# A change to a kernel

A Trainium2 kernel in raw Bass. Each change is traced through the code before it is run; then its result is given, and at the end why.

## The inputs

From the reference program:

~~~python
kernel_name = 'mk_sandwich_d1_jaxref_r8_baf5f8'
~~~

The reference program's inputs, by name, type and shape:

~~~text
L0_attn_x: float32 [4, 1024, 128]
L0_attn_w_qkv: float32 [384, 128]
L0_attn_w_out: float32 [128, 128]
L0_attn_sorf_signs: float32 [16, 4, 3, 64]
L0_attn_sorf_scales: float32 [16, 4, 64]
L0_ffn_gate_w: float32 [8, 128]
L0_ffn_gate_b: float32 [8]
L0_ffn_w1: float32 [8, 128, 512]
L0_ffn_b1: float32 [8, 512]
L0_ffn_w2: float32 [8, 512, 128]
L0_ffn_b2: float32 [8, 128]
~~~

## The kernel

This version passes the check below. Parts that the changes do not touch are left out, as marked.

~~~python
from contextlib import ExitStack
import numpy as np
import concourse.bass as bass
from concourse import mybir
F32 = mybir.dt.float32
F16 = mybir.dt.float16
I32 = mybir.dt.int32
U32 = mybir.dt.uint32
ALU = mybir.AluOpType
ACT = mybir.ActivationFunctionType
AX = mybir.AxisListType
P = 128
NC, L, E = 4, 1024, 128
NT = L // P
CH = 4
NH, D, M = 16, 8, 32
HG = P // M
NG = NH // HG
W = HG * (D + 1)
SP_ = 64
HALF = D // 2
# ... lines 22 to 24 left out
HC = HID // P
N = NC * L
TT = N // P
NB = 71
NBA = 24
NBB = NB - NBA
TA = TT // 2
assert NBA <= -(-(N - NX * (P - 1)) // P) and NBB >= (2 * N - NBA * P + NX * (P - 1)) // P
LN_EPS = 1e-5
DEN_EPS = 1e-6
CHUNKS = TT // CH
UN = 8
XR = 16
TQ = TT // 4
# ... lines 39 to 41 left out
ROUNDS = -(-NB // UN)
# ... lines 43 to 46 left out
def sandwich_kernel(nc, x, wqk, wv, wo, sgn1, sgn2, sgn3, scl, gate_w, gate_b, w1, b1, w2, b2,
                    had, hadp, hmask, smask, cost, sint, out):
    x_d = x.rearrange("(t p) e -> p t e", p=P)
    out_d = out.rearrange("(t p) e -> p t e", p=P)
    xn_d = nc.dram_tensor("xn_rows", (N, E), F32, kind="Internal").ap()
    y_d = nc.dram_tensor("y_rows", (2 * N + UN * P, E), F32, kind="Internal").ap()
# ... lines 53 to 55 left out
    with ExitStack() as ctx:
        def sb(name, shape, dt=F32):
            return ctx.enter_context(nc.sbuf_tensor(name, shape, dt))
        def sem(name):
            return ctx.enter_context(nc.semaphore(name))
        bank = [ctx.enter_context(nc.psum_tensor(f"bank{i}", [P, 512], F32)) for i in range(8)]
        T_BANK, V_BANK, Z_BANK, S_BANK = bank[0], bank[1], bank[2], bank[3]
        QK_BANK, PHI_BANK = bank[4:6], bank[6:8]
        RT_BANK = V_BANK, QK_BANK[0], V_BANK, QK_BANK[1]
        x_sb = sb("x_sb", [P, TT, E])
        x2_sb = x_sb
        logit = sb("logit", [P, TT, NX])
        eq_all = sb("eq_all", [P, TT, NH])
        ident = sb("ident", [P, P])
        ident16 = sb("ident16", [P, P], F16)
        wqk_sb, wv_sb, wo_sb = sb("wqk_sb", [P, 2 * E]), sb("wv_sb", [P, E]), sb("wo_sb", [P, E])
        gw_sb, gb_sb = sb("gw_sb", [P, NX]), sb("gb_sb", [P, NX])
        cos_sb, sin_sb = sb("cos_sb", [P, NT, HALF]), sb("sin_sb", [P, NT, 2, E // 2])
        sorf = sb("sorf", [P, NG, HG * M], F16)
        mhalf = sb("mhalf", [P, CH])
# ... lines 76 to 88 left out
        xn = sb("xn", [P, NT, E])
# ... lines 90 to 97 left out
        v_sb = sb("v_sb", [P, NT, E])
        vext = sb("vext", [P, NT, NG * W])
        qT, kT = sb("qT", [P, NG, L], F16), sb("kT", [P, NG, L], F16)
# ... lines 101 to 103 left out
        att = sb("att", [P, NT, E])
        attT = sb("attT", [P, 2, 512])
        zst, zmv = sb("zst", [P, 2, CH, 6]), sb("zmv", [P, 2, CH, 2])
        zvp, zr = sb("zvp", [P, 2, CH]), sb("zr", [P, 2, CH])
        z_sb = sb("z_sb", [P, 2, CH, E])
        yst, ymv = sb("yst", [P, 2, CH, 6]), sb("ymv", [P, 2, CH, 2])
        yvp, yr = sb("yvp", [P, 2, CH]), sb("yr", [P, 2, CH])
        xn2 = sb("xn2", [P, 2, CH, E])
        x2T = sb("x2T", [P, 2, 512])
        w1_sb, w2_sb = sb("w1_sb", [P, NX, HID]), sb("w2_sb", [P, NX, HC, E])
        w1c = sb("w1c", [P, 2, HID])
        b1_sb, b1T = sb("b1_sb", [NX * HC, P]), sb("b1T", [P, NX * HC])
        b2_all = sb("b2_all", [P, NX, E])
        rows = kphi[:, :, :].rearrange("p t f -> p (t f)")
        prob, expo = (rows[:, TT * NX * i:TT * NX * (i + 1)] for i in range(12, 14))
        tokens = lambda a: a.rearrange("p (t e) -> p t e", e=NX)
        experts = lambda a: a.rearrange("p (e t) -> p e t", e=NX)
        red = sb("red", [P, 6, TT])
        gates = sb("gates", [P, 2, TT])
        mask16, cum16 = sb("mask16", [P, NX, TT], F16), sb("cum16", [P, NX, TT], F16)
        tri16, ones16 = sb("tri16", [P, P], F16), sb("ones16", [P, P], F16)
        tie, steps128, fresh = sb("tie", [P, NX]), sb("steps128", [P, TT + 1]), sb("fresh", [P, NX * TT])
        fresh_a = sb("fresh_a", [P, NX * TA])
        mask_a, cum_a = sb("mask_a", [P, NX, TA], F16), sb("cum_a", [P, NX, TA], F16)
        count, nblk, bend, ones8 = (sb(n, [P, NX]) for n in ("count", "nblk", "bend", "ones8"))
        thr_a, bend_a, shift, limit = (sb(n, [P, NX]) for n in ("thr_a", "bend_a", "shift", "limit"))
        slots, slot_i = sb("slots", [P, 2, TT]), sb("slot_i", [P, 2, TT], I32)
        blk_i, row_i = sb("blk_i", [P, 2, TT], I32), sb("row_i", [P, 2, TT], I32)
        blk, row = sb("blk", [P, 2, TT]), sb("row", [P, 2, TT])
        iota_r, iota_b = sb("iota_r", [P, P], F16), sb("iota_b", [P, NBB], F16)
        iota_bf = sb("iota_bf", [1, NBB])
        place_of = sb("place_of", [P, TA])
        spare = sb("spare", [P, -(-NBB // UN) * UN])
        hot_r = rot4[:, :, :, :, :, :].rearrange("p t a g s x -> p (t a g s x)")\
            .rearrange("p (k t r) -> p k t r", k=2, r=P)
        hot = kT[:, :, :].rearrange("p g l -> p (g l)")
        hot_a = hot[:, 0:2 * TA * NBA].rearrange("p (k t b) -> p k t b", k=2, b=NBA)
        hot_b = hot[:, 2 * TA * NBA:2 * TA * NBA + 2 * TT * NBB].rearrange("p (k t b) -> p k t b", k=2, b=NBB)
# ... lines 142 to 145 left out
        idx = sb("idx", [P, 2, NB], U32)
# ... lines 147 to 152 left out
        xg = rope_sb[:, :, :].rearrange("p a f -> p (a f)").rearrange("p (n e) -> p n e", e=E)
        xgT = carve(XT, E)
        hid, y_sb = carve(2, HID), carve(UN, E)
        XG_BANK, H_BANK, Y_BANK = (bank[1], bank[0]), bank[4:6], bank[6:8]
        IDX_A, IDX_B = bank[1], bank[2]
        RANK_A, RANK_C, RANK_B = (b[:, 0:n * NX].rearrange("p (e t) -> p t e", e=NX)
                                  for b, n in ((bank[4], TA), (bank[3], TA + TQ), (bank[3], TT)))
        TOTAL_A, TOTAL_B = bank[4][:, TA * NX:TA * NX + NX], bank[3][:, TT * NX:TT * NX + NX]
        class Part:
            def __init__(self, first, tiles, at):
                self.ts, self.tiles = slice(first, first + tiles), tiles
                self.lg, self.red = logit[:, self.ts, :], red[:, :, self.ts]
                part = [at[:, tiles * NX * i:tiles * NX * (i + 1)] for i in range(5)]
                self.hit, self.cand, self.one1, self.one2, self.prob2 = part
                self.pair = at[:, 0:2 * tiles * NX].rearrange("p (k t e) -> p k t e", k=2, e=NX)
                self.ones = at[:, 2 * tiles * NX:4 * tiles * NX].rearrange("p (k t e) -> p k t e", k=2, e=NX)
        xn_flat = xn[:, :, :].rearrange("p t e -> p (t e)")
        part_a = Part(0, TA, xn_flat)
        part_c, part_d = Part(TA, TQ, rows), Part(TA + TQ, TQ, rows[:, 5 * TQ * NX:])
        slot_a, over_a = (xn_flat[:, TA * NX * i:TA * NX * i + TA * NX] for i in (5, 6))
        slot_b, over_b = (rows[:, TT * NX * i:TT * NX * (i + 1)] for i in range(3, 5))
        y1 = rows.rearrange("p (t e) -> p t e", e=E)
# ... lines 175 to 187 stand in the diff
            "ln1_var", "ln1_rstd", "xn_ready", "xt_done", "xt_copied", "qk_done", "v_done", "rope_read", "rh_ready", "rl_ready", "slot_zero",
            "rot_ready", "sq_done", "nrm_ready", "e_ready", "v_copied", "vext_ready",
            "rt_done", "rt_copied", "pk_done", "ek_done", "s_done", "s_ready", "pq_done", "eq_done",
            "nu_done", "nu_read", "at_done", "at_copied", "z_done", "z_read", "z_var",
            "z_rstd", "x2_ready", "y_var", "y_rstd", "xn2_ready",
            "x2t_done", "x2t_copied", "lg_done", "lg_read", "xn_st0", "xn_st1")}
        S = type("Sems", (), s)
        block = ctx.enter_context(nc.Block())
        def logit_bank(c, h):
            if isinstance(c, int) and c == NC - 1:
# ... lines 198 to 216 left out
        def _(sp):
            sp.dma_start(x_sb[:, 0:NT, :], x_d[:, 0:NT, :]).then_inc(S.x_first, 16)
            sp.dma_start(wqk_sb[:, :], wqk).then_inc(S.ld_proj, 16)
            sp.dma_start(wv_sb[:, :], wv).then_inc(S.ld_proj, 16)
            for dst, src in ((had_sb[:, :], had), (hadp_sb[:, :], hadp), (s2_sb[:, :], sgn2),
                             (s3_sb[:, :], sgn3), (s1_sb[:, :], sgn1.to_broadcast([SP_, P])),
                             (hm_sb[:, :], hmask), (scl_sb[:, :], scl.to_broadcast([P, NH * M]))):
                sp.dma_start(dst, src).then_inc(S.ld_set, 16)
            sp.dma_start(cos_sb[:, :, :], cost).then_inc(S.ld_cos, 16)
            sp.dma_start(sin_sb[:, :, :, :], sint).then_inc(S.ld_sin, 16)
            sp.dma_start(x_sb[:, NT:, :], x_d[:, NT:, :]).then_inc(S.x_rest, 16)
            for dst, src in ((wo_sb[:, :], wo), (sm_sb[:, :], smask), (gw_sb[:, :], gate_w),
                             (gb_sb[:, :], gate_b.to_broadcast([P, NX]))):
                sp.dma_start(dst, src).then_inc(S.ld_gate, 16)
            sp.dma_start(b1_sb[:, :], b1.rearrange("e (c m) -> (e c) m", m=P)).then_inc(S.ld_b, 16)
            sp.dma_start(b2_all[:, :, :].rearrange("p x o -> p (x o)"),
                         b2.rearrange("x o -> (x o)").unsqueeze(0).to_broadcast([P, NX * E])).then_inc(S.ld_b, 16)
            sp.dma_start(w1_sb[:, :, :], w1.rearrange("x p f -> p x f")).then_inc(S.ld_w, 16)
            sp.dma_start(w2_sb[:, :, :, :], w2.rearrange("x (c p) o -> p x c o", p=P)).then_inc(S.ld_w, 16)
            def store(c, h):
                sp.wait_ge(S.xn2_ready, 2 * c + h + 1)
                at = NT * (c % 2) + CH * h
                sp.dma_start(xn_v[c // 2, :, at:at + CH, :], xn2[:, h, :, :])\
# ... lines 240 to 245 left out
                step(c, c > 0, c < NC, c < NC - 1)
            for i in range(UN):
                sp.wait_ge(s[f"s_land{i}"], 16 * len(range(i, NB, UN)))
            def load(k, q):
                at = CH * (k % (CHUNKS // 2))
                for half, dst in enumerate((y1, y2)):
                    sp.dma_start(dst[:, CH * k:CH * k + CH, :], y_v[half][2 * k // CHUNKS, :, at:at + CH, :])\
                        .then_inc(S.y_ld1 if q else S.y_ld0, 16)
            for k in range(CHUNKS):
# ... lines 255 to 264 stand in the diff
            def settle(ins):
                ins.then_inc(S.pool_own, 1)
                own[0] += 1
                pool.wait_ge(S.pool_own, own[0])
            settle(pool.memset(ident[:, :], 0.0))
            settle(pool.affine_select(out=ident[:, :], in_=ident[:, :], compare_op=ALU.not_equal, fill=1.0,
                                      base=0, pattern=[[-1, P]], channel_multiplier=1))
            settle(pool.memset(mhalf[:, :], -0.5))
            pool.memset(s_sb[:, :], 0.0)
            pool.tensor_copy(ident16[:, :], ident[:, :]).then_inc(S.pool_const, 1)
            pool.memset(rot4[:, :, :, :, SLOTS - 1, :].rearrange("p t a g x -> p (t a g) x"), 0.0)\
                .then_inc(S.slot_zero, 1)
            def route_constants():
# ... lines 278 to 283 left out
                settle(pool.memset(ebp[:, :, :], 0.0))
                pool.affine_select(out=tri16[:, :], in_=tri16[:, :], compare_op=ALU.is_gt, fill=0.0,
                                   base=1, pattern=[[-1, P]], channel_multiplier=1)
                for t, tiles in ((fresh, TT), (fresh_a, TA)):
                    pool.affine_select(out=t[:, :], in_=t[:, :], compare_op=ALU.not_equal, fill=0.0,
                                       base=0, pattern=[[0, NX], [1, tiles]], channel_multiplier=0)
                for t, pattern, b, m in (
                        (tie, [[-1, NX]], NX, 0), (steps128, [[P, TT + 1]], 0, 0), (iota_r, [[1, P]], 0, 0),
                        (iota_b, [[1, NBB]], 0, 0), (iota_bf, [[1, NBB]], 0, 0), (place_of, [[1, TA]], 1, TA),
# ... lines 293 to 296 left out
            def power(src, dst, h, have, value, done):
                pool.wait_ge(have, value)
                pool.tensor_tensor(dst[:, h, :], src[:, h, :], mhalf[:, :], ALU.pow).then_inc(done, 1)
            def scale_z(c, h):
                power(zvp, zr, h, S.z_var, 2 * c + h + 1, S.z_rstd)
                pool.wait_ge(S.z_rstd, 2 * c + h + 1)
                pool.tensor_tensor(zb[:, h, :], zm[:, h, :], zr[:, h, :], ALU.mult).then_inc(S.z_bias, 1)
            def scale_y(c, h):
                power(yvp, yr, h, S.y_var, 2 * c + h + 1, S.y_rstd)
                pool.wait_ge(S.y_rstd, 2 * c + h + 1)
                pool.tensor_tensor(yb[:, h, :], ym[:, h, :], yr[:, h, :], ALU.mult).then_inc(S.y_bias, 1)
            def add_rotated(c, p):
# ... lines 309 to 311 left out
                for h in range(2):
                    src = slice(h * E // 2, h * E // 2 + E // 2)
                    ins = pool.tensor_tensor(
# ... lines 315 to 318 left out
                        .rearrange("p a (g x) -> p a g x", g=NG), ALU.add)
# ... lines 320 to 325 left out
            def add_x(c, h):
                pool.wait_ge(S.z_read, 2 * c + h + 1)
                pool.tensor_tensor(x2_sb[:, bass.ds(NT * c + CH * h, CH), :],
                                   x_sb[:, bass.ds(NT * c + CH * h, CH), :], z_sb[:, h, :, :],
                                   ALU.add).then_inc(S.x2_ready, 1)
            def scale_v(c, h):
                pool.wait_ge(S.e_ready, 2 * c + h + 1)
                pool.wait_ge(S.v_copied, 2 * c + h + 1)
                ts = slice(CH * h, CH * h + CH)
                pool.tensor_tensor(
                    vext[:, ts, :].rearrange("p t (h d) -> p (t h) d", d=D + 1)[:, :, 0:D],
                    v_sb[:, ts, :].rearrange("p t (h d) -> p (t h) d", d=D),
                    bc(ek[:, ts, :].rearrange("p t h -> p (t h)"), 2, D),
                    ALU.mult).then_inc(S.vext_ready, 1)
            def step(c, prev, cur, nxt):
                if prev:
                    power(zvp, zr, 0, S.z_var, 2 * c - 1, S.z_rstd)
# ... lines 343 to 347 left out
                if prev:
                    add_x(c - 1, 0)
                    power(yvp, yr, 0, S.y_var, 2 * c - 1, S.y_rstd)
                    power(zvp, zr, 1, S.z_var, 2 * c, S.z_rstd)
# ... lines 352 to 359 left out
                if prev:
                    power(yvp, yr, 1, S.y_var, 2 * c, S.y_rstd)
# ... lines 362 to 375 left out
            with pool.Fori(1, NC - 1) as c:
                step(c, True, True, True)
            last = NC - 1
            power(zvp, zr, 0, S.z_var, 2 * last - 1, S.z_rstd)
# ... lines 380 to 383 left out
            def gather(n):
# ... lines 385 to 387 left out
                pool.indirect_dma_start(
                    out=xg[:, k, :], out_offset=None, in_=xn_d[0:N // 2, :] if n < NBA else xn_d,
                    in_offset=bass.IndirectOffsetOnAxis(ap=idx[:, 0, n:n + 1], axis=0)).then_inc(s[f"g_land{k}"], 16)
            def scatter(n):
                k = n % UN
                pool.wait_ge(S.y_ready, n + 1)
                pool.indirect_dma_start(
                    out=y_d, out_offset=bass.IndirectOffsetOnAxis(ap=idx[:, 1, n:n + 1], axis=0),
# ... lines 396 to 403 left out
                scatter(n)
                gather(XR + n)
            for n in range(NBA - XR, NBA - 2):
                scatter(n)
            pool.wait_ge(S.xn_st0, 16 * NC)
            pool.wait_ge(S.xn_st1, 16 * NC)
            pool.wait_ge(S.idx_ready, 2)
            ahead = NBA
            for n in range(NBA - 2, NB):
                while ahead < min(NB, 2 * (n - NBA + 3) + NBA, n + XR - 1):
# ... lines 414 to 436 stand in the diff
                act.wait_ge(have, value)
                act.activation(dst, src, ACT.Copy).then_inc(done, 1)
            def features_k(c, t):
                act.wait_ge(S.pk_done, NT * c + t + 1)
                act.activation(kphi[:, t, :], PHI_BANK[t % 2][:, :], ACT.Exp).then_inc(S.ek_done, 1)
            def features_q(c, j):
                act.wait_ge(S.pq_done, 2 * NG * c + j + 1)
                h, g = j // NG, j % NG
                act.activation(qphi[:, g, 512 * h:512 * h + 512], PHI_BANK[j % 2][:, :],
# ... lines 446 to 454 left out
            def rot_high(c, p):
                act.wait_ge(S.rot_ready, 4 * c + p + 1)
                act.activation(rot4[:, 2 * p:2 * p + 2, :, :, 0:SLOTS:2, :].rearrange("p t a g s x -> p (t a g) s x"),
                               bc(rot[:, p % 2, :].rearrange("p (b x) -> p b x", x=2 * GH), 2, 2), ACT.Copy)\
                    .then_inc(S.rh_ready, 1)
            def factors(c, h):
                act.wait_ge(S.nrm_ready, 4 * c + 2 * h + 2)
                ts = slice(CH * h, CH * h + CH)
                act.activation(eq_all[:, bass.ds(NT * c + CH * h, CH), :], nrm[:, ts, 0, :], ACT.Exp, scale=-0.5)
                act.activation(vext[:, ts, :].rearrange("p t (h d) -> p t h d", d=D + 1)[:, :, :, D],
                               nrm[:, ts, 1, :], ACT.Exp, scale=-0.5)
                act.activation(ek[:, ts, :], nrm[:, ts, 1, :], ACT.Exp, scale=-0.5).then_inc(S.e_ready, 1)
            def copy_rot(c, p, q):
                act.wait_ge(S.rt_done, 8 * c + 4 * q + p + 1)
                act.activation((qT if q else kT)[:, :, 2 * P * p:2 * P * p + 2 * P],
                               RT_BANK[p][:, :].bitcast(F16).rearrange("p (g t) -> p g t", g=NG), ACT.Copy)\
# ... lines 471 to 541 left out
            with act.Fori(1, NC - 1) as c:
                step(c, True, True, True)
            def scaled(dst, src, r, b, done):
                for t in range(CH):
                    ins = act.activation(dst[t], src[t], ACT.Identity, scale=r[t], bias=b[t])
                ins.then_inc(done, 1)
            def root(v, sd, h, have, value, done):
                act.wait_ge(have, value)
                act.activation(sd[:, h, :], v[:, h, :], ACT.Sqrt).then_inc(done, 1)
            def z_normalise(c, h, src):
                act.wait_ge(S.x2_ready, 2 * c + h - 1)
                act.wait_ge(S.z_bias, 2 * c + h - 4)
                scaled([z_sb[:, h, t, :] for t in range(CH)], [src[:, E * t:E * t + E] for t in range(CH)],
                       [zr[:, h, t:t + 1] for t in range(CH)], [zb[:, h, t:t + 1] for t in range(CH)], S.z_read)
            def y_normalise(c, h):
                act.wait_ge(S.xn_st1 if h else S.xn_st0, 16 * c)
                act.wait_ge(S.y_bias, 2 * c + h - 3)
                scaled([xn2[:, h, t, :] for t in range(CH)], [x2_sb[:, NT * c + CH * h + t, :] for t in range(CH)],
# ... lines 560 to 580 left out
            root(yvp, ysd, 1, S.y_var, 2 * c, S.y_rstd)
            copy(T_BANK[:, :], attT[:, 1, :], S.at_done, 2 * c + 2, S.at_copied)
            y_normalise(c - 1, 1)
            def first_weight(n):
# ... lines 585 to 587 left out
                act.activation(w1c[:, n % 2, :], w1_sb[:, bass.ds(here, 1), :].rearrange("p o f -> p (o f)"),
                               ACT.Copy).then_inc(S.w1_ready, 1)
                of[n] = here
            def rectify(n):
                act.wait_ge(S.h_done, n + 1)
                for c in range(HC):
                    ins = act.activation(
                        hid[:, n % 2, P * c:P * c + P], H_BANK[n % 2][:, P * c:P * c + P], ACT.Relu,
                        bias=b1T[:, :].rearrange("p (x c) -> p x c", c=HC)[:, bass.ds(of[n], 1), c])
# ... lines 597 to 600 left out
            root(zvp, zsd, 0, S.z_var, 2 * NC - 1, S.z_rstd)
# ... lines 602 to 604 left out
            root(zvp, zsd, 1, S.z_var, 2 * NC, S.z_rstd)
            for n in range(NB):
# ... lines 607 to 609 left out
                if n + 2 < NB and n + 2 != NBA:
# ... lines 611 to 613 left out
                if n == 1:
                    root(yvp, ysd, 0, S.y_var, 2 * NC - 1, S.y_rstd)
                if n == 2:
                    root(yvp, ysd, 1, S.y_var, 2 * NC, S.y_rstd)
                    y_normalise(last, 0)
                if n == 3:
                    y_normalise(last, 1)
                if n == 5:
                    copy(Z_BANK[:, :], x2T[:, 0, :], S.x2t_done, 2 * NC - 1, S.x2t_copied)
                if n == 7:
                    copy(Z_BANK[:, :], x2T[:, 1, :], S.x2t_done, 2 * NC, S.x2t_copied)
# ... lines 625 to 651 stand in the diff
            def transposes(dst, tiles, done):
                for i, src in enumerate(tiles):
                    ins = pe.transpose(dst[:, P * i:P * i + P], src, ident[:, :])
                ins.then_inc(done, 1)
            def x_transposes(c, h):
                pe.wait_ge(S.xn_ready, 2 * c + h + 1)
                transposes(T_BANK if h else V_BANK, [xn[:, CH * h + t, :] for t in range(CH)], S.xt_done)
            def project(c, p):
                pe.wait_ge(S.xt_copied, 2 * c + p // 2 + 1)
                if p >= 2 or not (isinstance(c, int) and c == 0):
                    pe.wait_ge(S.rope_read, 4 * c + p - 1)
                for t in (2 * p, 2 * p + 1):
                    ins = pe.matmul(QK_BANK[p % 2][:, 2 * E * (t % 2):2 * E * (t % 2 + 1)],
                                    xT[:, P * t:P * t + P], wqk_sb[:, :], start=True, stop=True)
                ins.then_inc(S.qk_done, 1)
            def project_v(c, h):
                if h:
                    pe.wait_ge(S.v_copied, 2 * c + 1)
                for t in range(CH):
                    ins = pe.matmul(V_BANK[:, E * t:E * t + E], xT[:, P * (CH * h + t):P * (CH * h + t) + P],
                                    wv_sb[:, :], start=True, stop=True)
                ins.then_inc(S.v_done, 1)
            def rot_transposes(c, p, q):
                dst = RT_BANK[p][:, :].bitcast(F16)
                for g in range(NG):
                    for t in range(2):
                        at = 2 * P * g + P * t
                        ins = pe.transpose(dst[:, at:at + P],
# ... lines 680 to 682 left out
            def phi_k(c, t):
                for g in range(NG):
                    ins = pe.matmul(PHI_BANK[t % 2][:, P * g:P * g + P], kT[:, g, P * t:P * t + P], sorf[:, g, :],
                                    start=True, stop=True, skip_group_check=True)
                ins.then_inc(S.pk_done, 1)
            def sums(c, t):
# ... lines 689 to 695 left out
                for g in range(NG):
                    ins = pe.matmul(S_BANK[:, W * g:W * g + W], kphi[:, t, P * g:P * g + P],
                                    vext[:, t, W * g:W * g + W], start=(t == 0 and g == 0), stop=(t == NT - 1),
                                    skip_group_check=True)
                if t == NT - 1:
                    ins.then_inc(S.s_done, 1)
            def phi_q(c, j):
# ... lines 703 to 707 left out
                pe.matmul(PHI_BANK[j % 2][:, :], sorf[:, g, :], qT[:, g, 512 * h:512 * h + 512],
# ... lines 709 to 726 left out
            def out_project(c, h, dst=Z_BANK):
                pe.wait_ge(S.at_copied, 2 * c + h + 1)
                for t in range(CH):
                    ins = pe.matmul(dst[:, E * t:E * t + E], attT[:, h, P * t:P * t + P], wo_sb[:, :],
# ... lines 731 to 736 left out
            def third_transform():
                pe.wait_ge(S.u_ready, 2)
                for g in range(NG):
                    ins = pe.matmul(PHI_BANK[1][:, M * g:M * g + M],
                                    u3[:, g, :, :, :].rearrange("p s h x -> p (s h x)"),
                                    had_sb[:, 0:M], start=True, stop=True, skip_group_check=True)
# ... lines 743 to 752 left out
            def rank(n, mask, cum, tiles, ranks, totals=None):
# ... lines 754 to 756 left out
                pe.matmul(dst, tri16[:, :], mask[:, :, 0:tiles], start=True, stop=False, skip_group_check=True)
                ins = pe.matmul(dst, ones16[:, :], cum[:, :, 0:tiles], start=False, stop=True, skip_group_check=True)
# ... lines 759 to 761 left out
            def place_a(k, h):
                pe.wait_ge(S.hot_ready, 2 * k + h + 1)
                for t in range(TQ * h, TQ * h + TQ):
                    ins = pe.matmul(IDX_A[:, NBA * k:NBA * k + NBA], hot_r[:, k, t, :], hot_a[:, k, t, :],
                                    start=(k + t == 0), stop=False, skip_group_check=True)
                ins.then_inc(S.placed, 1)
            def place_b(k, h):
                pe.wait_ge(S.hot_ready, 6 + 2 * k + h + 1)
                c = 2 * k + h
                for t in range(TA * h, TA * h + TA):
                    ins = pe.matmul(IDX_B[:, NBB * c:NBB * c + NBB], hot_r[:, k, t, :], hot_b[:, k, t, :],
                                    start=(k + t == 0), stop=False, skip_group_check=True)
# ... lines 774 to 873 left out
            def last_step(c):
                for t in range(NT):
# ... lines 876 to 893 left out
                    if t == 5:
                        pe.wait_ge(S.rt_copied, 8 * c + 6)
                        rank(1, mask_a, cum_a, TA, RANK_A, TOTAL_A)
# ... lines 897 to 920 left out
            def gather_transpose(n):
# ... lines 922 to 924 left out
                pe.transpose(XG_BANK[n % 2][:, 0:E], xg[:, n % XR, :], ident[:, :]).then_inc(S.xg_done, 1)
# ... lines 926 to 932 left out
            def output(n):
                pe.wait_ge(S.hid_ready, n + 1)
                if n >= 2:
                    pe.wait_ge(S.y_ready, n - 1)
                e = of.pop(n)
                for c in range(HC):
                    ins = pe.matmul(Y_BANK[n % 2][:, 0:E], hid[:, n % 2, P * c:P * c + P],
                                    w2_sb[:, bass.ds(e, 1), c, :].rearrange("p o f -> p (o f)"),
                                    start=(c == 0), stop=(c == HC - 1), skip_group_check=True)
                    if c == 0 and n + 1 != NBA and n + 1 < NB:
                        of[n + 1] = expert(n + 1)
                ins.then_inc(S.y_done, 1)
            def block_step(n):
# ... lines 946 to 949 left out
                if n + 2 < NB and not NBA <= n + 2 < NBA + 2:
# ... lines 951 to 957 left out
            pe.transpose(T_BANK[:, 0:NX * HC], b1_sb[:, :], ident[0:NX * HC, 0:NX * HC]).then_inc(S.b1_done, 1)
            pe.wait_ge(S.sorf_ready, 1)
            step(0, False, True, True)
            with pe.Fori(1, NC - 1) as c:
# ... lines 962 to 970 left out
            for n in range(NBA):
# ... lines 972 to 978 left out
                if n == 6:
                    pe.wait_ge(S.z_read, 2 * NC)
                    rank(2, mask16, cum16, TA + TQ, RANK_C)
# ... lines 982 to 989 left out
                if 19 <= n <= 21:
                    place_b((n - 19) // 2, (n - 19) % 2)
                if n == 12:
                    rank(3, mask16, cum16, TT, RANK_B, TOTAL_B)
            place_b(1, 1)
            output(NBA - 1)
            gather_transpose(NBA)
            gather_transpose(NBA + 1)
            of[NBA] = expert(NBA)
# ... lines 999 to 1004 stand in the diff
            base = [0]
            def mark(ins):
                ins.then_inc(S.dve_done, 1)
                done[0] += 1
            def settle():
                dve.wait_ge(S.dve_done, base[0] + done[0])
            def statistics(tiles, st, m, v, h, ready, minus_mean=None):
                for t, src in enumerate(tiles):
                    ins = dve.bn_stats(st[:, h, t, :], src)
                mark(ins)
                settle()
                if minus_mean is None:
                    dve.tensor_copy(carrier[:, 0:1], mhalf[:, 0:1])
                for t in range(CH):
                    ins = dve.bn_aggr(m[:, h, t, :], st[:, h, t, :])
                mark(ins)
                settle()
                if minus_mean is not None:
                    dve.tensor_scalar(minus_mean[:, h, :], m[:, h, :, 0], -1.0, None, ALU.mult)
                dve.tensor_scalar(v[:, h, :], m[:, h, :, 1], LN_EPS, None, ALU.add).then_inc(ready, 1)
            def normalise(dst, src, m, r, h, finished):
                for t in range(CH):
                    ins = dve.tensor_scalar(dst[t], src[t], m[:, h, t, 0:1], r[:, h, t:t + 1],
                                            ALU.subtract, ALU.mult)
                ins.then_inc(finished, 1)
            def x_tiles(c, h):
                return [x_sb[:, bass.ds(NT * c + CH * h + t, 1), :].rearrange("p o e -> p (o e)")
                        for t in range(CH)]
            def rope(c, p):
# ... lines 1034 to 1039 left out
                dve.tensor_tensor(rc[:, p % 2, :].rearrange("p (t r i) -> p t r i", t=2, i=HALF),
                                  qk[:, :].rearrange("p (t r i) -> p t r i", t=2, i=HALF),
                                  bc(cos_sb[:, 2 * p:2 * p + 2, :], 2, 2 * E // HALF), ALU.mult)
                for h in range(2):
                    dst, src = (b.rearrange("p (t a h f) -> p t a h f", t=2, a=2, h=2)[:, :, :, k]
                                for b, k in ((rs_[:, p % 2, :], h), (qk[:, :], 1 - h)))
                    ins = dve.tensor_tensor(dst, src, bc(sin_sb[:, 2 * p:2 * p + 2, h, :], 2, 2), ALU.mult)
                ins.then_inc(S.rope_read, 1)
            def squares(c, p):
                dve.wait_ge(S.sq_done, 4 * c + p + 1)
                dve.tensor_reduce(
                    nrm[:, 2 * p:2 * p + 2, :, :].rearrange("p t a (g h) -> p (t a g) h", g=NG),
                    sq[:, p % 2, :].rearrange("p (b s h i) -> p b h s i", s=2, h=HG, i=HALF),
                    AX.XY, ALU.add).then_inc(S.nrm_ready, 1)
            def mask_sums(c):
                dve.wait_ge(S.s_done, c + 1)
                dve.tensor_tensor(s_sb[:, :].rearrange("p (g w) -> p g w", g=NG)[:, :, 0:W],
                                  S_BANK[:, 0:NG * W].rearrange("p (g w) -> p g w", g=NG),
                                  bc(sm_sb[:, :], 1, NG), ALU.mult).then_inc(S.s_ready, 1)
            def divide(c, n):
                dve.wait_ge(S.nu_done, 4 * c + n + 1)
                nu = PHI_BANK[n % 2][:, 0:2 * NG * W].rearrange("p (t h d) -> p t h d", t=2, d=D + 1)
                eqs = eq_all[:, bass.ds(NT * c + 2 * n, 2), :]
                d0, d1, d2, d3 = (den[:, n % 2, k, :, :] for k in range(4))
                mark(dve.scalar_tensor_tensor(out=d0, in0=nu[:, :, :, D], scalar=1.0 / M, in1=eqs,
                                              op0=ALU.mult, op1=ALU.mult))
                settle()
                mark(dve.tensor_scalar(d1, d0, DEN_EPS, None, ALU.max))
                settle()
                mark(dve.reciprocal(d2, d1))
                settle()
                mark(dve.scalar_tensor_tensor(out=d3, in0=d2, scalar=1.0 / M, in1=eqs,
                                              op0=ALU.mult, op1=ALU.mult))
                settle()
                dve.tensor_tensor(
                    att[:, 2 * n:2 * n + 2, :].rearrange("p t (h d) -> p (t h) d", d=D),
                    nu.rearrange("p t h d -> p (t h) d")[:, :, 0:D],
                    bc(d3.rearrange("p t h -> p (t h)"), 2, D), ALU.mult).then_inc(S.nu_read, 1)
            def z_statistics(c, h, src=Z_BANK, minus_mean=None):
                dve.wait_ge(S.z_done, 2 * c + h + 1)
                statistics([src[:, E * t:E * t + E] for t in range(CH)], zst, zmv, zvp, h, S.z_var, minus_mean)
            def z_normalise(c, h, src=Z_BANK):
                dve.wait_ge(S.z_rstd, 2 * c + h + 1)
                normalise([z_sb[:, h, t, :] for t in range(CH)], [src[:, E * t:E * t + E] for t in range(CH)],
                          zmv, zr, h, S.z_read)
            def x2_tiles(c, h):
                return [x2_sb[:, bass.ds(NT * c + CH * h + t, 1), :].rearrange("p o e -> p (o e)")
                        for t in range(CH)]
            def y_statistics(c, h, minus_mean=None):
                dve.wait_ge(S.x2_ready, 2 * c + h + 1)
                statistics(x2_tiles(c, h), yst, ymv, yvp, h, S.y_var, minus_mean)
            def y_normalise(c, h):
# ... lines 1092 to 1094 left out
                normalise([xn2[:, h, t, :] for t in range(CH)], x2_tiles(c, h), ymv, yr, h, S.xn2_ready)
            def read_logits(c, h):
                dve.wait_ge(S.lg_done, 2 * c + h + 1)
                dve.tensor_tensor(logit[:, bass.ds(NT * c + CH * h, CH), :],
                                  logit_bank(c, h)[:, 0:NX * CH].rearrange("p (t e) -> p t e", e=NX),
                                  bc(gb_sb[:, :], 1, CH), ALU.add).then_inc(S.lg_read, 1)
            def step(c, prev, cur, nxt):
                if prev:
                    z_statistics(c - 1, 0)
                if nxt:
                    for h in range(2):
                        statistics(x_tiles(c + 1, h), bst, mv, vpe, h, S.ln1_var)
                if prev:
                    z_normalise(c - 1, 0)
                if nxt:
                    for h in range(2):
                        dve.wait_ge(S.ln1_rstd, 2 * c + 3 + h)
                        normalise([xn[:, CH * h + t, :] for t in range(CH)], x_tiles(c + 1, h), mv, rstd, h,
# ... lines 1113 to 1151 left out
            for h in range(2):
                statistics(x_tiles(0, h), bst, mv, vpe, h, S.ln1_var)
            for h in range(2):
                dve.wait_ge(S.ln1_rstd, h + 1)
                normalise([xn[:, CH * h + t, :] for t in range(CH)], x_tiles(0, h), mv, rstd, h, S.xn_ready)
            dve.wait_ge(S.ld_set, 7 * 16)
            mark(dve.tensor_tensor(u1[:, :], hadp_sb[:, :], s1_sb[:, :], ALU.mult))
            settle()
            def by_head(ap):
                return ap.rearrange("k (s h i) -> k s h i", s=2, i=HALF)
            for a in range(2):
                ins = dve.tensor_tensor(by_head(u2[:, :])[:, a], by_head(u1[:, :])[:, a],
                                        bc(s2_sb[:, :], 2, HALF), ALU.mult)
# ... lines 1165 to 1170 left out
            for a in range(2):
                for slot in range(SLOTS):
                    ins = dve.tensor_tensor(
# ... lines 1174 to 1176 left out
                        bc(s3_sb[:, :].rearrange("k (g h) -> k g h", g=NG), 3, HALF), ALU.mult)
# ... lines 1178 to 1184 left out
            mark(dve.tensor_tensor(scaled, scaled, bc(bc(hm_sb[:, :], 2, M), 1, NG), ALU.mult))
            squares(0, 2)
            dve.wait_ge(S.t3_done, 1)
            mark(dve.tensor_scalar(t3[:, :, :], PHI_BANK[1][:, 0:NG * M].rearrange("p (g m) -> p g m", g=NG),
# ... lines 1189 to 1208 left out
            def link(ins):
                mark(ins)
                settle()
# ... lines 1212 to 1256 left out
            def rows_of(part):
                ts = part.ts
# ... lines 1259 to 1264 left out
            def row_columns(k, tiles):
                for t in tiles:
                    at = t % TA
# ... lines 1268 to 1274 left out
            def indices_a():
# ... lines 1276 to 1280 left out
                dve.tensor_scalar(idx[:, 0, 0:NBA], v, -1.0, None, ALU.add).then_inc(S.idx_ready, 1)
                mark(dve.scalar_tensor_tensor(out=idx[:, 1, 0:NBA], in0=v, scalar=-1.0, in1=far,
                                              op0=ALU.add, op1=ALU.add))
            def indices_b():
# ... lines 1285 to 1288 left out
                dve.tensor_tensor(both, ix[:, 0:2, :], ix[:, 2:4, :], ALU.add)
                link(dve.tensor_tensor(far, ix[:, 2, :], ix[:, 3, :], ALU.add))
                dve.tensor_scalar(low, ix[:, 5, :], 0.0, float(N // 2), ALU.is_gt, ALU.mult)
                link(dve.tensor_tensor(v, ix[:, 4, :], ix[:, 5, :], ALU.add))
                link(dve.tensor_tensor(row1, v, low, ALU.add))
                dve.tensor_scalar(idx[:, 0, NBA:], row1, -1.0, 0.0, ALU.add, ALU.max).then_inc(S.idx_ready, 1)
                dve.tensor_scalar(far, far, 0.0, float(N), ALU.is_gt, ALU.mult)
                link(dve.scalar_tensor_tensor(out=spot, in0=v, scalar=1.0, in1=spare[:, 0:NBB],
                                              op0=ALU.is_lt, op1=ALU.mult))
                link(dve.tensor_tensor(far, far, spot, ALU.add))
                mark(dve.scalar_tensor_tensor(out=idx[:, 1, NBA:], in0=row1, scalar=-1.0, in1=far,
                                              op0=ALU.add, op1=ALU.add))
            def expert_words(first, n, ends):
# ... lines 1302 to 1304 left out
                link(dve.tensor_reduce(ebf[:, 0:n], eb, AX.X, ALU.add))
                link(dve.tensor_scalar(flat_eb, ebf[:, 0:n], float(NX - 1), None, ALU.min))
                link(dve.tensor_tensor(digits[:, r0:r1, :], ebp[:, r0:r1, :], bc(digit[:, :], 1, r1 - r0), ALU.mult))
                link(dve.tensor_reduce(word_f[:, r0:r1], digits[:, r0:r1, :], AX.X, ALU.add))
                dve.tensor_copy(words_i[:, r0:r1], word_f[:, r0:r1]).then_inc(S.eb_ready, 1)
            def take_rows(n):
                dve.wait_ge(S.xg_done, n + 1)
                dve.tensor_copy(xgT[:, n % XT, :], XG_BANK[n % 2][:, 0:E]).then_inc(S.xg_copied, 1)
            def take_result(n):
# ... lines 1314 to 1318 left out
                dve.tensor_tensor(y_sb[:, k, :], Y_BANK[n % 2][:, 0:E],
                                  b2_all[:, bass.ds(e, 1), :].rearrange("p o f -> p (o f)"), ALU.add)\
                    .then_inc(S.y_ready, 1)
            expert = experts_of(dve)
            def blocks(n):
                if n + 2 < NB:
# ... lines 1325 to 1327 left out
            def gates_of(part):
                pr = tokens(prob)[:, part.ts, :]
                link(dve.tensor_tensor(part.pair, part.ones, bc(pr, 1, 2), ALU.mult))
                mark(dve.tensor_reduce(gates[:, :, part.ts], part.pair, AX.X, ALU.add))
            def z_scale(h):
                dve.wait_ge(S.z_rstd, 2 * last + h + 1)
                link(dve.reciprocal(zr[:, h, :], zsd[:, h, :]))
                dve.scalar_tensor_tensor(out=zb[:, h, :], in0=zmv[:, h, :, 0], scalar=-1.0, in1=zr[:, h, :],
                                         op0=ALU.mult, op1=ALU.mult).then_inc(S.z_bias, 1)
            def y_scale(c, h):
                dve.wait_ge(S.y_rstd, 2 * c + h + 1)
                link(dve.reciprocal(yr[:, h, :], ysd[:, h, :]))
                dve.scalar_tensor_tensor(out=yb[:, h, :], in0=ymv[:, h, :, 0], scalar=-1.0, in1=yr[:, h, :],
                                         op0=ALU.mult, op1=ALU.mult).then_inc(S.y_bias, 1)
            def add_x(c, h):
                dve.wait_ge(S.z_read, 2 * c + h + 1)
                ts = slice(NT * c + CH * h, NT * c + CH * h + CH)
                dve.tensor_tensor(x2_sb[:, ts, :], x_sb[:, ts, :], z_sb[:, h, :, :], ALU.add).then_inc(S.x2_ready, 1)
# ... lines 1346 to 1354 left out
            mark(dve.tensor_copy(mask16[:, :, part_a.ts], mask_a[:, :, :]))
# ... lines 1356 to 1358 left out
            places(RANK_A, slot_a, over_a, ALU.is_ge, TA)
            slots_of(part_a, tokens(slot_a))
            rows_of(part_a)
            blocks_of(part_a.ts)
            z_statistics(c - 1, 1, Z_BANK, zm)
# ... lines 1364 to 1366 left out
            for k in range(2):
                for h in range(2):
                    row_columns(k, range(TQ * h, TQ * h + TQ))
                    block_columns(hot_a, NBA, k, slice(TQ * h, TQ * h + TQ)).then_inc(S.hot_ready, 1)
# ... lines 1371 to 1405 left out
            link(dve.tensor_tensor(part_c.pair, part_c.ones, bc(RANK_C[:, part_c.ts, :], 1, 2), ALU.mult))
            dve.tensor_reduce(slots[:, :, part_c.ts], part_c.pair, AX.X, ALU.add).then_inc(S.rank_read, 1)
# ... lines 1408 to 1410 left out
            row_columns(0, range(TA, TA + TQ)).then_inc(S.hot_ready, 1)
            blocks(8)
            row_columns(1, range(TA, TA + TQ)).then_inc(S.hot_ready, 1)
# ... lines 1414 to 1428 left out
            places(RANK_B, slot_b, over_b, ALU.is_lt, TT)
            blocks(15)
            for part in (part_a, part_c, part_d):
                slots_of(part, tokens(slot_b)[:, part.ts, :])
            blocks(16)
            rows_of(part_d)
            link(dve.tensor_copy(slot_i[:, :, 0:TA + TQ], slots[:, :, 0:TA + TQ]))
            blocks_of(slice(0, TT))
            blocks(17)
            block_columns(hot_b, NBB, 0, slice(0, TA)).then_inc(S.hot_ready, 1)
            blocks(18)
            row_columns(0, range(TA + TQ, TT))
            block_columns(hot_b, NBB, 0, slice(TA, TT)).then_inc(S.hot_ready, 1)
            blocks(19)
            block_columns(hot_b, NBB, 1, slice(0, TA)).then_inc(S.hot_ready, 1)
            blocks(20)
            row_columns(1, range(TA + TQ, TT))
            block_columns(hot_b, NBB, 1, slice(TA, TT)).then_inc(S.hot_ready, 1)
# ... lines 1447 to 1454 left out
            for n in range(NBA + 1, NB + 1):
# ... lines 1456 to 1458 left out
                        .then_inc(S.sm_sub, 1)
                if n == NBA + 6:
                    dve.wait_ge(S.sm_exp, 1)
                    link(dve.tensor_reduce(red[:, 4, :], tokens(expo), AX.X, ALU.add))
                    link(dve.reciprocal(red[:, 5, :], red[:, 4, :]))
                if n == NBA + 7:
                    link(dve.tensor_tensor(tokens(prob), tokens(expo), bc(red[:, 5, :], 2, NX), ALU.mult))
                if n == NBA + 8:
                    gates_of(part_a)
# ... lines 1468 to 1488 stand in the diff
    had = np.ones((1, 1), np.float32)
    while had.shape[0] < SP_:
        had = np.block([[had, had], [had, -had]]).astype(np.float32)
    rows = np.arange(P)
    half, head, i = rows // (P // 2), rows // HALF % NH, rows % HALF
    hadp = np.ascontiguousarray(had[:, 2 * i + half])
    hmask = ((rows // HALF % HG)[:, None] == np.arange(HG)).astype(np.float32)
    smask = (rows[:, None] // M == np.arange(W) // (D + 1)).astype(np.float32)
    freqs = (np.float32(10000.0) ** (-np.arange(0, D, 2, dtype=np.float32) / np.float32(D))).astype(np.float32)
# ... lines 1498 to 1503 left out
def kernel(L0_attn_x, L0_attn_w_qkv, L0_attn_w_out, L0_attn_sorf_signs, L0_attn_sorf_scales,
# ... lines 1505 to 1511 left out
    qk = a["qkv"][:2 * E].reshape(2, NH, HALF, 2, E).transpose(4, 0, 3, 1, 2).reshape(E, 2 * E)
    signs = a["signs"][:, 0]
    arrays = dict(
        x=a["x"].reshape(N, E), wqk=qk, wv=a["qkv"][2 * E:].T, wo=a["wo"].T,
# ... lines 1516 to 1523 left out
    out = nc.dram_tensor("out", (N, E), F32, kind="ExternalOutput").ap()
    sandwich_kernel(nc, *args, out)
    got = run_bass_kernel_spmd(nc, [named], core_ids=[0])
    return got.results[0]["out"].reshape(NC, L, E)
~~~

## The check

Each version is built for the chip and then run in the instruction-level simulator with its race detector on. The run must end, and the outputs must be finite and agree with the reference within bounds. A version can fail by a data race, a semaphore race, a deadlock, NaN or inf, wrong values, a read of memory that it has not written, or a refusal by the build. The simulator fills memory that was never written with NaN and refuses most reads of bytes that still belong to an earlier tile.

## Change 1, to the kernel above

~~~diff
--- before.py
+++ after.py
@@ -175,13 +175,20 @@
         y2 = w2_sb[:, :, :, :].rearrange("p x c e -> p (x c) e")
         zm, zb = sb("zm", [P, 2, CH]), sb("zb", [P, 2, CH])
         ym, yb = sb("ym", [P, 2, CH]), sb("yb", [P, 2, CH])
+        weights = [a.rearrange("p (n e) -> p n e", e=P) for a in (
+            hot_r.rearrange("p k t r -> p (k t r)").bitcast(F32), hot.bitcast(F32),
+            qT[:, :, :].rearrange("p g l -> p (g l)").bitcast(F32))]
+        U_BANK = [bank[i] for i in (3, 2, 0, 1, 4, 5, 6, 7)]
+        u_tile = lambda k, t: U_BANK[(2 * k + t // 2) % 8][:, E * (t % 2):E * (t % 2) + E]
+        def weight(k, t):
+            return weights[0][:, t, :] if k == 0 else weights[1 + t // TA][:, t % TA, :]
         zsd, ysd = sb("zsd", [P, 2, CH]), sb("ysd", [P, 2, CH])
         s = {k: sem(k) for k in (
             "route_const", "sm_sub", "sm_exp", "masks", "ranked", "hot_ready", "placed", "rank_read", "z_bias", "y_bias", "b1_done", "b1_copied",
             "idx_ready", "eb_ready", "xg_done", "xg_copied", "w1_ready", "h_done", "hid_ready",
             "y_done", "y_ready", "u_done", "f_var", "f_rstd", "f_norm",
             "o_ready", *(f"g_land{i}" for i in range(XR)), *(f"s_land{i}" for i in range(UN)),
-            "y_ld0", "y_ld1", "f_bias", "o_st",
+            "y_ld0", "y_ld1", "f_bias", "o_st", "gates_done",
                         "x_first", "x_rest", "ld_set", "ld_proj", "ld_cos", "ld_sin", "ld_gate", "ld_w",
             "ld_b", "pool_const", "dve_done", "act_own", "pool_own",
             "b_ready", "t2_done", "t3_done", "u_ready", "sorf_ready",
@@ -255,10 +262,14 @@
                 if k >= 2:
                     sp.wait_ge(S.y_ld1 if k % 2 else S.y_ld0, 32 * (k // 2))
                 load(k, k % 2)
-            with sp.Fori(0, CHUNKS) as k:
+            with sp.Fori(0, CHUNKS - 1) as k:
                 sp.wait_ge(S.o_ready, k + 1)
                 sp.dma_start(out_d[:, bass.ds(CH * k, CH), :], y2[:, bass.ds(CH * k, CH), :]).then_inc(S.o_st, 16)
-            sp.wait_ge(S.o_st, 16 * CHUNKS)
+            for half in range(2):
+                at = CH * (CHUNKS - 1) + CH // 2 * half
+                sp.wait_ge(S.o_ready, CHUNKS + half)
+                sp.dma_start(out_d[:, at:at + CH // 2, :], y2[:, at:at + CH // 2, :]).then_inc(S.o_st, 16)
+            sp.wait_ge(S.o_st, 16 * (CHUNKS + 1))
         @block.gpsimd
         def _(pool):
             own = [0]
@@ -414,23 +425,10 @@
                     gather(ahead)
                     ahead += 1
                 scatter(n)
-            def power_f(k, q):
-                pool.wait_ge(S.f_var, k + 1)
-                pool.tensor_tensor(zr[:, q, :], zvp[:, q, :], mhalf[:, :], ALU.pow).then_inc(S.f_rstd, 1)
-                pool.wait_ge(S.f_rstd, k + 1)
-                pool.tensor_tensor(zb[:, q, :], zm[:, q, :], zr[:, q, :], ALU.mult).then_inc(S.f_bias, 1)
-            def add_x2(k):
-                pool.wait_ge(S.f_norm, k + 1)
+            with pool.Fori(0, CHUNKS - 1) as k:
+                pool.wait_ge(S.f_norm, 2 * k + 2)
                 ts = bass.ds(CH * k, CH)
                 pool.tensor_tensor(y2[:, ts, :], x2_sb[:, ts, :], y1[:, ts, :], ALU.add).then_inc(S.o_ready, 1)
-            power_f(0, 0)
-            power_f(1, 1)
-            with pool.Fori(0, CHUNKS // 2 - 1) as pair:
-                for q in range(2):
-                    add_x2(2 * pair + q)
-                    power_f(2 * pair + 2 + q, q)
-            for q in range(2):
-                add_x2(CHUNKS - 2 + q)
         @block.scalar
         def _(act):
             def copy(src, dst, have, value, done):
@@ -625,27 +623,20 @@
                 if n == NBA + 4:
                     act.wait_ge(S.sm_sub, 1)
                     act.activation(expo, prob, ACT.Exp).then_inc(S.sm_exp, 1)
-            def weigh(k, q):
-                act.wait_ge(S.y_ld1 if q else S.y_ld0, 16 * (k - q) + 32)
-                for t in range(CH):
-                    at = bass.ds(CH * k + t, 1)
-                    ins = act.activation(tile(y1, at), tile(y1, at), ACT.Copy, scale=gates[:, 0, at])
-                ins.then_inc(S.u_done, 1)
-            def normalise(k, q):
+                if n == NB - 1:
+                    act.activation(zsd[:, 0, :], zvp[:, 0, :], ACT.Sqrt)
+            def normalise(k):
                 act.wait_ge(S.f_bias, k + 1)
                 for t in range(CH):
-                    at = bass.ds(CH * k + t, 1)
-                    ins = act.activation(tile(y1, at), tile(y2, at), ACT.Identity, scale=zr[:, q, t:t + 1],
-                                         bias=zb[:, q, t:t + 1])
-                ins.then_inc(S.f_norm, 1)
-            weigh(0, 0)
-            weigh(1, 1)
-            with act.Fori(0, CHUNKS // 2 - 1) as pair:
-                for q in range(2):
-                    weigh(2 * pair + 2 + q, q)
-                    normalise(2 * pair + q, q)
-            for q in range(2):
-                normalise(CHUNKS - 2 + q, q)
+                    ins = act.activation(y1[:, CH * k + t, :], u_tile(k, t), ACT.Identity,
+                                         scale=zr[:, k % 2, t:t + 1], bias=zb[:, k % 2, t:t + 1])
+                    if t % 2:
+                        ins.then_inc(S.f_norm, 1)
+            for k in range(CHUNKS):
+                root(zvp, zsd, k % 2, S.f_var, k + 1, S.f_rstd)
+                if k:
+                    normalise(k - 1)
+            normalise(CHUNKS - 1)
         @block.tensor
         def _(pe):
             pe.wait_ge(S.pool_const, 1)
@@ -999,6 +990,23 @@
             for n in range(NBA, NB):
                 block_step(n)
             output(NB - 1)
+            def combine(k):
+                pe.wait_ge(S.y_ld1 if k % 2 else S.y_ld0, 32 * (k // 2) + 32)
+                for t in range(CH):
+                    if k >= 4 and t % 2 == 0:
+                        pe.wait_ge(S.f_norm, 2 * (k - 4) + t // 2 + 1)
+                    for half, y in enumerate((y1, y2)):
+                        ins = pe.matmul(u_tile(k, t), weight(half, CH * k + t), y[:, CH * k + t, :],
+                                        start=(half == 0), stop=(half == 1), skip_group_check=True)
+                    if t % 2:
+                        ins.then_inc(S.u_done, 1)
+            pe.wait_ge(S.gates_done, 1)
+            for i in range(WARM):
+                pe.matmul(U_BANK[1][:, E * (i % CH):E * (i % CH) + E], weight(0, i % TT), ident[:, :],
+                          start=True, stop=True, skip_group_check=True)
+            pe.wait_ge(S.y_ready, NB)
+            for k in range(CHUNKS):
+                combine(k)
         @block.vector
         def _(dve):
             done = [0]
@@ -1468,21 +1476,47 @@
                 if n == NBA + 9:
                     gates_of(part_c)
                     gates_of(part_d)
-            def combine(k, q):
-                dve.wait_ge(S.u_done, k + 1)
+                    settle()
+                if NBA + 10 <= n < NBA + 10 + TT:
+                    t = n - NBA - 10
+                    for k in range(2):
+                        ins = dve.tensor_scalar(weight(k, t), ident[:, :], gates[:, k, t:t + 1], None, ALU.mult)
+                    if t == TT - 1:
+                        ins.then_inc(S.gates_done, 1)
+            def spread(k):
+                q = k % 2
                 for t in range(CH):
-                    at = slice(CH * k + t, CH * k + t + 1)
-                    ins = dve.scalar_tensor_tensor(out=tile(y2, at), in0=tile(y2, at), scalar=gates[:, 1, at],
-                                                   in1=tile(y1, at), op0=ALU.mult, op1=ALU.add)
+                    if t % 2 == 0:
+                        dve.wait_ge(S.u_done, 2 * k + t // 2 + 1)
+                    ins = dve.bn_stats(zst[:, q, t, :], u_tile(k, t))
                 mark(ins)
                 settle()
                 if k >= 2:
-                    dve.wait_ge(S.f_bias, k - 1)
-                statistics([tile(y2, slice(CH * k + t, CH * k + t + 1)) for t in range(CH)], zst, zmv, zvp, q,
-                           S.f_var, zm)
-            for k in range(CHUNKS):
-                combine(k, k % 2)
+                    dve.wait_ge(S.f_norm, 2 * (k - 1))
+                for t in range(CH):
+                    ins = dve.bn_aggr(zmv[:, q, t, :], zst[:, q, t, :])
+                mark(ins)
+                settle()
+                dve.tensor_scalar(zvp[:, q, :], zmv[:, q, :, 1], LN_EPS, None, ALU.add).then_inc(S.f_var, 1)
+            def scale(k):
+                q = k % 2
+                dve.wait_ge(S.f_rstd, k + 1)
+                link(dve.reciprocal(zr[:, q, :], zsd[:, q, :]))
+                dve.scalar_tensor_tensor(out=zb[:, q, :], in0=zmv[:, q, :, 0], scalar=-1.0, in1=zr[:, q, :],
+                                         op0=ALU.mult, op1=ALU.mult).then_inc(S.f_bias, 1)
+            spread(0)
+            for k in range(1, CHUNKS):
+                spread(k)
+                scale(k - 1)
+            scale(CHUNKS - 1)
+            dve.wait_ge(S.o_ready, CHUNKS - 1)
+            for half in range(2):
+                dve.wait_ge(S.f_norm, 2 * CHUNKS - 1 + half)
+                at = CH * (CHUNKS - 1) + CH // 2 * half
+                ts = slice(at, at + CH // 2)
+                dve.tensor_tensor(y2[:, ts, :], x2_sb[:, ts, :], y1[:, ts, :], ALU.add).then_inc(S.o_ready, 1)
 MARKS = 28
+WARM = 36
 def tile(t, at):
     return t[:, at, :].rearrange("p o e -> p (o e)")
 def _constants():
~~~

### Trace

1. The diff, in order.
- New views: `weights` over rot4 (`hot_r`), kT (`hot`) and qT as F32; `U_BANK` over all eight PSUM banks; `u_tile`; semaphore `gates_done`.
- SP: seven looped stores plus two half-chunk stores; final `o_st` count 16 * 9.
- Pool: power and bias work removed; seven adds of x2 and y1 remain.
- ACT: weighing removed; an early Sqrt at `n == NB - 1`; roots and normalisation reading PSUM.
- PE: 36 warm matmuls, then `combine`.
- DVE: diagonal weights, then `spread`, `scale` and the last two half adds.

2. Shapes. N = 4096, TT = 32, TA = 16, CHUNKS = 8. `place_b` indexes `hot_r[:, k, t, :]` with t up to 31, so `hot_r` holds 2*32*128 = 8192 F16, which is 4096 F32 or 32 tiles of 128. kT and qT each hold 4*1024 = 4096 F16, which is 16 F32 tiles. `weight(1, 31)` is `weights[2][:, 15, :]`, the last tile. All indices are in bounds. The change adds no SBUF tensor.

3. Are weights written over bytes still needed? `n` runs 25..71, and weights are written at n = 34..65, so t covers 0..31. `hot_r` and `hot` are last read by `place_b`. `indices_b` consumes that result, and Pool cannot gather block 24 onward without its `idx_ready`, so the DVE is past it by n = 34. qT is last read by `phi_q`, before the attention sums that `divide` waits on through `nu_done`. Lines 142 to 152 are left out and might alias more; no printed line shows it.

4. Are `gates` ready? `gates_of` marks its reduce, and the new `settle()` at n = 33 waits for every mark. The Trainium skill warns that a scalar operand can be read stale on the same engine without a semaphore; this settle supplies one. `ident` was settled by Pool before any of the Pool increments the DVE later waits on. `gates_done` rises on the last weight written.

5. Warm matmuls write `U_BANK[1]` = bank 2. DVE readers of IDX_B precede `gates_done` in DVE order. The ACT copy of Z_BANK at n = 7 precedes much later ACT work that PE consumes through `hid_ready`. This access is ordered.

6. `combine`. Chunk 0 uses banks 3 and 2, chunk 1 banks 0 and 1, chunk 2 banks 4 and 5, chunk 3 banks 6 and 7, and chunk 4 is back on 3 and 2. `pe.wait_ge(S.y_ready, NB)` closes the old readers of the XG, H and Y banks. Chunk 4, t = 0 waits `f_norm` >= 1, which normalise(0) raises after t = 1; t = 2 waits 2. Chunk 7, t = 2 waits 2*3+1+1 = 8, the end of normalise(3). Two tiles share a bank, and the second tile's start clears the bits of the first, but the first group has already stopped, and clearing leaves data alone, as the Trainium skill states of PSUM. Values are diag(g0) y1 + diag(g1) y2, which is right.

7. `spread` reads a bank only after `u_done` 2k + t//2 + 1, raised after that bank's second tile. ACT reads it only after `f_bias`, raised after the settled statistics. No bank has two engines at once.

8. Does the pipeline deadlock? spread(2) waits `f_norm` >= 2, from normalise(0). ACT runs root(0), root(1), normalise(0); normalise(0) needs scale(0), which follows spread(1). It proceeds. spread(7) waits 12 = normalise(5), which ACT issues after root(6). No cycle.

9. Reuse of statistics buffers: zr and zb of chunk k are rewritten after `f_norm` 2(k-1), so normalise(k-2) is complete. zvp at chunk k is rewritten after scale(k-2) waited `f_rstd` k-1, so root(k-2) has read it. These waits close the roots themselves; the early Sqrt is not a root and has no increment.

10. The early Sqrt: `act.activation(zsd[:, 0, :], zvp[:, 0, :], ACT.Sqrt)` reads zvp half 0. The next writer of those bytes is `dve.tensor_scalar(zvp[:, q, :], ...)` in spread(0). Does anything order the read before that write? spread(0) waits `u_done` 1 and 2 and its own marks. PE's combine(0) waits `y_ld0`, `gates_done` and `y_ready` NB. `y_ld0` comes from SP after scatter landings, which come from Pool after `y_ready`. `y_ready` 71 follows output(70), which follows `hid_ready` from rectify(70). That ACT increment is issued before the Sqrt, since the Sqrt is the last statement of the loop body on its last trip.

11. Can a later ACT increment cover it? The next one is root(0)'s `f_rstd`, which first waits `f_var` >= 1, raised by the very write in question. On the DVE, `f_norm` is first waited on by spread(2). No increment issued by ACT after the Sqrt reaches the DVE before its first write of zvp. The Sqrt carries no `then_inc`. The engines are unsynchronised apart from semaphores, as the Trainium skill puts it, so this read and write are unordered. In time the Sqrt normally finishes long before; only a semaphore chain would order it.

12. Its destination, zsd half 0, is rewritten by root(0) on ACT and read by the DVE after `f_rstd`; the earlier DVE read in `z_scale` precedes `z_bias`. For the DVE's reads that side closes.

13. Stores. Pool raises `o_ready` to 7. The DVE waits 7 before raising it to 8 and 9, so the increments are ordered. SP waits 1..7, 8, 9, and nine stores give 144. The DVE half adds wait `f_norm` 15 and 16, the last two increments of normalise(7).

14. Weighing. Shapes, banks, counts and values hold. A remaining fault is the unordered pair on zvp[:, 0, :]: the ACT read at `n == NB - 1` against the DVE write in spread(0). A detector that follows semaphore chains should report it on any schedule; one that needs real overlap would miss it. The forecast is a data race, with the left-out aliases as a minor risk.

Verdict before the run: it fails with a data race (chance of passing: 36 in 100).

### Result

The version failed with a data race.

~~~text
RaceCondition: Single-core race (core 0)
WRITE(zvp) without proper synchronization with prior op READ(zvp) which is Activation instruction #575, but this WRITE is only synchronized with Activation instructions through #574.
Prior Instruction I-4356 : ACT Activation out=[dt.float32@zsd_set:[[8, 128], [1, 4]]] in=[dt.float32@zvp_set:[[8, 128], [1, 4]], 0, 1, 0] func=ActivationFunctionType.Sqrt 
Current Instruction I-11139 : DVE TensorScalarPtr wait:S[dve_done]>=233 out=[dt.float32@zvp_set:[[8, 128], [1, 4]]] in=[dt.float32@zmv_set+1:[[16, 128], [2, 4]], 0.00001] op0=AluOpType.add reverse0=False op1=AluOpType.bypass reverse1=False apply_transpose=False is_tensor_scalar_addr=False is_scalar_tensor_tensor=False is_tensor_tensor_scan=False negate_second_output=False  update:S[f_var]++1
~~~

## Trying a fix

Steps 10 and 11 found this: ACT #575 is the early Sqrt at `n == NB - 1`, and the DVE write of zvp, synchronized only through #574, is spread(0)'s. One repair takes an input and a destination with no later writer; yvp half 0 and ysd half 0 qualify and keep the early Sqrt.

~~~diff
--- before.py
+++ after.py
@@ -625,5 +625,5 @@
                     act.activation(expo, prob, ACT.Exp).then_inc(S.sm_exp, 1)
                 if n == NB - 1:
-                    act.activation(zsd[:, 0, :], zvp[:, 0, :], ACT.Sqrt)
+                    act.activation(ysd[:, 0, :], yvp[:, 0, :], ACT.Sqrt)
             def normalise(k):
                 act.wait_ge(S.f_bias, k + 1)
~~~

ACT already waited for the last yvp half 0 values in its root at `n == 1`, and no printed line writes them afterwards. The old ysd half 0 is read before `y_bias` 3, which y_normalise(last, 0) should await at `n == 2`; nothing reads the new values. No count or space changes. The remaining risk is a fault in the combine, store or normalise tail that the first report hid; the printed waits there close, so a pass is likely. Chance of passing: 87 in 100.

The patched version passed the check.

The pass confirms that the moved Sqrt leaves no reported race and that the combine, store and normalise tail holds under this check; the patched version was not run on a chip. The patch cures the reported fault by removing the conflicting read, moves the Sqrt's write from `zsd` half 0 to `ysd` half 0, and adds no wait. A different input is one repair, not the only one: an increment raised after the Sqrt, with a DVE wait for it before the write of `zvp`, would also order the pair and keep the early Sqrt. It gives up nothing printed: the early Sqrt stays in place. That `ysd` half 0 has been read by then leans on a left-out call of `y_scale`.

## Why change 1 failed

The deciding rule comes from the message: a write needs a semaphore chain from every earlier read of its bytes on another engine, and an increment issued before the read cannot carry it. Before the change the tail had no ACT read of `zvp`. The last such reads were the roots, whose `z_rstd` the DVE awaits in `z_scale`.

By the code a chip would likely not be harmed: the Sqrt result in `zsd` is dead if `root(0)`, which rewrites it on ACT before `scale(0)` reads it, lands after it. That the Sqrt serves only to load the table set early is likely, not printed. No chip result is shown.

The trace in hindsight. The forecast was right. Steps 10 and 11 decided it, and they hold: they follow the `u_done` and `y_ready` chain to an ACT increment before the Sqrt and place `f_rstd` after the write. Step 10 rests on the call of `rectify`, which stands in left-out lines; the "through #574" of the message agrees with it. Steps 3 and 12 also lean on left-out lines, for aliases and for the call of ACT's `z_normalise`, whose `z_bias` wait is printed. The result settles the doubt in step 14: the detector follows synchronisation and needs no real overlap. The pass of the patched version settles the open aliases for that check alone. Step 12 showed that `root(0)` rewrites `zsd`, but did not draw from it that the racing value is dead.

To carry over. When a change adds an instruction with no increment, such as an early activation whose result is unused, check each buffer it reads for a later writer on another engine, and look for an increment that is raised after that read and reaches the writer before its write, directly or through a chain of semaphores. A later increment on the same in-order engine can serve, so the added instruction need not carry its own.
